# A change to a kernel

A Trainium2 kernel in Tile. Each change is traced through the code before it is run; then its result is given, and at the end why.

## The inputs

From the reference program:

~~~python
kernel_name = 'mk_xattn_seq_d2_seqx_r4_242e9b'
~~~

The reference program's inputs, by name, type and shape:

~~~text
x: float32 [2, 1024, 256]
ctx_1024: float32 [2, 64, 256]
mask_BxS2_ik0: int32 [2, 64]
L0_xattn_sa_ln_g: float32 [256]
L0_xattn_sa_ln_b: float32 [256]
L0_xattn_sa_in_w: float32 [768, 256]
L0_xattn_sa_in_b: float32 [768]
L0_xattn_sa_out_w: float32 [256, 256]
L0_xattn_sa_out_b: float32 [256]
L0_xattn_ca_q_ln_g: float32 [256]
L0_xattn_ca_q_ln_b: float32 [256]
L0_xattn_ca_kv_ln_g: float32 [256]
L0_xattn_ca_kv_ln_b: float32 [256]
L0_xattn_ca_in_w: float32 [768, 256]
L0_xattn_ca_in_b: float32 [768]
L0_xattn_ca_out_w: float32 [256, 256]
L0_xattn_ca_out_b: float32 [256]
L0_xattn_moe_ln_g: float32 [256]
L0_xattn_moe_ln_b: float32 [256]
L0_xattn_router_w: float32 [8, 256]
L0_xattn_router_b: float32 [8]
L0_xattn_e_fc1_w: float32 [8, 1024, 256]
L0_xattn_e_fc1_b: float32 [8, 1024]
L0_xattn_e_fc2_w: float32 [8, 256, 1024]
L0_xattn_e_fc2_b: float32 [8, 256]
L1_xattn_ln0_w: float32 [256]
L1_xattn_ln0_b: float32 [256]
L1_xattn_qkv_w: float32 [768, 256]
L1_xattn_sa_proj_w: float32 [256, 256]
L1_xattn_ln1_w: float32 [256]
L1_xattn_ln1_b: float32 [256]
L1_xattn_q_w: float32 [256, 256]
L1_xattn_k_w: float32 [256, 256]
L1_xattn_v_w: float32 [256, 256]
L1_xattn_ca_proj_w: float32 [256, 256]
L1_xattn_ln2_w: float32 [256]
L1_xattn_ln2_b: float32 [256]
L1_xattn_fc1_w: float32 [1024, 256]
L1_xattn_fc1_b: float32 [1024]
L1_xattn_fc2_w: float32 [256, 1024]
L1_xattn_fc2_b: float32 [256]
~~~

## The kernel

This version passes the check below. Parts that the changes do not touch are left out, as marked.

~~~python
from contextlib import ExitStack
import concourse.bass as bass
import concourse.tile as tile
from concourse import mybir
from concourse.masks import make_identity
from concourse._compat import with_exitstack
F32 = mybir.dt.float32
I32 = mybir.dt.int32
U32 = mybir.dt.uint32
AF = mybir.ActivationFunctionType
ALU = mybir.AluOpType
AX = mybir.AxisListType
PSUM = bass.MemoryType.PSUM
ENG = mybir.EngineType
P = 128
B, S, D, H, DH = 2, 1024, 256, 16, 16
SK = 64
E, DFF = 8, 1024
NT = B * S // P
TB = S // P
HP = H * 32
# ... lines 22 to 27 stand in the diff
NSLOT = 2 * B * S // 256 + E - 1
NMORE = NSLOT - E
PART = B * S
NROWS = 18 * 1024
M_TOK, M_E0, M_G0, M_G1 = range(4)
WIDE = D + 4
LNS = ["sa", "cq", "ckv", "moe", "ln0", "ln1", "ln2"]
C_LN = {n: 4 * i for i, n in enumerate(LNS)}
C_Q = [28 + 8 * i for i in range(4)]
C_K = [32 + 8 * i for i in range(4)]
# ... lines 38 to 44 left out
C_RB = 131
C_VB = 132
NCOL = 137
R_SEL = 0
NROW = 128
W_O, W_V, W_Q, W_K = 0, 512, 1024, 1536
NSELF = 2048
X_Q, NCROSS = 512, 1536
X_K, X_V, NCTX = 0, 1024, 1536
# ... lines 54 to 62 stand in the diff
    def add(self, steps, cost, **k):
        self.tasks.append(Task(steps, cost, **k))
    def advance(self, t, cell=0):
        cost = next(t.steps, None)
# ... lines 67 to 73 stand in the diff
        return cost
    def step(self, cell):
        while True:
            able = [t for t in self.tasks if t.first <= cell and self.made.issuperset(t.after)]
# ... lines 78 to 84 stand in the diff
        for t in sorted(self.tasks, key=lambda t: t.last):
            cost += max(0.0, t.left)
            most = max(most, cost / max(1, t.last - cell))
        return most
    def until(self, mark):
        for t in [t for t in self.tasks if t.mark == mark]:
            for m in t.after:
                self.until(m)
# ... lines 93 to 104 stand in the diff
    tc: tile.TileContext,
    x_in: bass.AP,
    ctx_in: bass.AP,
    mask_in: bass.AP,
# ... lines 109 to 118 left out
):
    nc = tc.nc
    const = ctx.enter_context(tc.tile_pool(name="const", bufs=1))
    wpool = ctx.enter_context(tc.tile_pool(name="wpool", bufs=1))
    small = ctx.enter_context(tc.tile_pool(name="small", bufs=2))
    psum = ctx.enter_context(tc.tile_pool(name="psum", bufs=1, space=PSUM))
    ctx.enter_context(
# ... lines 126 to 128 left out
    free = list(range(8))
    def bank():
        i = free.pop(0)
        return i, banks[:, i, :]
# ... lines 133 to 135 left out
    cols = const.tile([P, NCOL], F32, name="cols")
# ... lines 137 to 141 left out
        of, n, tag = (cross_w, NCROSS, "wc") if i % 2 else (self_w, NSELF, "ws")
# ... lines 143 to 145 left out
    nc.sync.dma_start(out=cols, in_=cols_in)
    load_x(1)
    load_attention(0)
    obs = [small.tile([P, D], F32, tag="xn", name=f"ob{i}", bufs=6) for i in range(2)]
# ... lines 150 to 155 left out
    mask_i = const.tile([1, B * SK], I32, name="mask_i")
    nc.sync.dma_start(out=mask_i, in_=mask_in)
    rw = const.tile([P, 2, E], F32, name="rw")
    nc.sync.dma_start(out=rw, in_=router_w)
    tri = const.tile([P, P], F32, name="tri")
    nc.sync.dma_start(out=tri, in_=tri_in)
    ident = const.tile([P, P], F32, name="ident")
    make_identity(nc, ident)
# ... lines 164 to 167 left out
    spread = [const.tile([P, 4, P], F32, name=f"spread{i}") for i in range(2)]
    spread_c = const.tile([P, 4, P], F32, name="spread_c")
    for t in (*spread, spread_c):
# ... lines 171 to 175 left out
    mask_f = const.tile([1, B * SK], F32, name="mask_f")
    bias_out = [const.tile([P, D], F32, name=f"bias_out{i}") for i in range(2)]
    kbd = const.tile([P, 4, B, 4 * SK], F32, name="kbd")
    vbd = const.tile([P, B, H // 2, 64], F32, name="vbd")
    nc.gpsimd.memset(kbd, 0.0)
    nc.gpsimd.memset(vbd, 0.0)
    for u in range(2):
        half = slice(SK * u, SK * (u + 1))
# ... lines 184 to 206 stand in the diff
            xns.append(xn)
        return xns
    def turned(xns):
        i, tp = bank()
        tp = tp.rearrange("p (k n) -> p k n", k=2)
        for n, xn in enumerate(xns):
            for k in range(2):
                nc.tensor.transpose(tp[:, k, n * P : (n + 1) * P], xn[:, k * P : (k + 1) * P], ident)
        return i, tp
    def affine(dst, i, tp, ln):
        c = C_LN[ln]
        for k in range(2):
            nc.scalar.activation(
                dst[:, k, :], tp[:, k, :], AF.Identity,
# ... lines 221 to 237 stand in the diff
    def add_bias(first, nt, bias):
        for t0 in range(first, first + nt, 2):
            xb = x_sb[:, t0 : t0 + 2, :]
            nc.gpsimd.tensor_tensor(xb, xb, bias.unsqueeze(1).to_broadcast([P, 2, D]), ALU.add)
    def project_task(src, w, first, t0, n):
        i, p = bank()
        p = p.rearrange("p (c d) -> p c d", d=D)
        for c in range(n):
            for k in range(2):
                nc.tensor.matmul(
                    p[:, c, :],
                    lhsT=src[:, k, (t0 + c) * P : (t0 + c + 1) * P],
# ... lines 250 to 253 left out
        xb = x_sb[:, first : first + n, :]
        nc.vector.tensor_tensor(xb, xb, p[:, :n, :], ALU.add)
        free.append(i)
        yield 2.0
    def fold_bias(i):
        w = weights[i]
        vbc = small.tile([P, 2, P], F32, tag="xn", name=f"vbc{i}", bufs=6)
        c = C_VB + 2 * i
        nc.vector.tensor_copy(vbc, cols[:, c : c + 2].unsqueeze(2).to_broadcast([P, 2, P]))
        n, pb = bank()
# ... lines 264 to 274 left out
    def compact(o, dst, sm, at):
        for j in range(4):
            nc.sync.dma_start(
                out=dst[at + DH * j : at + DH * (j + 1), :], in_=o[32 * j : 32 * j + DH, :]
# ... lines 279 to 291 left out
    def divide(dst, by):
        nc.gpsimd.tensor_tensor(dst, dst, by, ALU.mult)
    def self_attention(layer, tail, extra, when_ready):
        att = 2 * layer
        w = weights[att]
        names = f"s{layer}"
        opool = tail.enter_context(tc.tile_pool(name=f"opool{layer}", bufs=2))
        vpool = tail.enter_context(tc.tile_pool(name=f"vpool{layer}", bufs=2))
        pools = ExitStack()
        qpool = pools.enter_context(tc.tile_pool(name=f"qpool{layer}", bufs=1, side="right"))
        KS = [qpool.tile([P, S], F32, name=f"KS{layer}{i}") for i in range(NK)]
        QS = [qpool.tile([P, 512], F32, name=f"QS{layer}{i}") for i in range(4)]
        for i in range(NK):
            nc.gpsimd.tensor_copy(KS[i], cols[:, C_ONE : C_ONE + 1].to_broadcast([P, S]))
            if i < 4:
                nc.gpsimd.memset(QS[i], 0.0)
        stream, later = Stream(), {}
        def at_cell(cell, go):
            later.setdefault(cell, []).append(go)
        extra(stream, vpool, at_cell)
        ncell = 64 * B
        xT, V, ot, sums, acc = {}, {}, {}, {}, {}
        QB, mx = {}, {}
        exps = {}
        now = [-99]
        def norm(b):
            xT[b] = vpool.tile([P, 2, S], F32, tag="xT", name=f"xT_{names}{b}", bufs=1)
            yield from norm_task(
                b * TB, TB, "sa" if layer == 0 else "ln0", xT[b], f"{names}{b}"
            )
            if layer == 0:
# ... lines 323 to 325 left out
        def values(b):
            V[b] = vpool.tile([P, TB, H, VW], F32, tag="v", name=f"v_{names}{b}")
            nc.gpsimd.memset(V[b].rearrange("p c h d -> p (c h) d")[:, :, DH:], 1.0)
            for c0 in range(0, TB, 2):
                i, p = bank()
                p = p.rearrange("p (c d) -> p c d", d=D)
                for n in range(2):
                    for k in range(2):
                        nc.tensor.matmul(
                            p[:, n, :],
                            lhsT=xT[b][:, k, (c0 + n) * P : (c0 + n + 1) * P],
# ... lines 337 to 344 left out
                free.append(i)
                yield 2.0
        def project_heads(b, pair, blks, at, bias, tag):
            stage = qpool.tile(
                [P, 512 * len(blks)], F32, tag=tag, name=f"{tag}_{names}{b}{pair}{blks[0]}"
            )
            for n, blk in enumerate(blks):
                i, p = bank()
                for k in range(2):
                    nc.tensor.matmul(
                        p,
                        lhsT=w[:, at + k * D + pair * P : at + k * D + (pair + 1) * P],
                        rhs=xT[b][:, k, blk * 512 : (blk + 1) * 512],
# ... lines 358 to 360 left out
                nc.scalar.activation(
                    stage[:, 512 * n : 512 * (n + 1)], p, AF.Identity,
                    bias=cols[:, bias + pair : bias + pair + 1],
                )
                free.append(i)
                yield stage
        def spread_head(dst, stage, j, queue):
            queue.dma_start(
                out=dst[32 * (j % 4) : 32 * (j % 4) + DH, :], in_=stage[DH * j : DH * (j + 1), :]
            )
# ... lines 371 to 389 stand in the diff
            for sk in project_heads(0, 0, (0, 1), W_K, C_K[att], "stk"):
                pass
            for j in range(8):
                spread_head(QS[j // 4], sq, j, (nc.sync, nc.scalar)[j % 2])
                spread_head(KS[j // 4], sk, j, (nc.scalar, nc.sync)[j % 2])
            yield 5.2
        def add_heads(h):
            if h == 0:
                stream.add(first_heads(), 5.2, mark=("Q", 0), after=[("norm", 0)])
                return
            b, qh, g = h // 8, h // 4 % 2, h % 4
            last = 8 * h - LEAD - 4
            if qh == 0:
                first = -99 if b == 0 else 8 * (4 + 4 * b + g + 1 - NK) + 10
                stream.add(
                    keys(b, g // 2), 3.6, first=first, last=last, mark=("K", h),
                    after=[("norm", b)],
                )
            stream.add(
                queries(b, qh, g // 2), 1.8, first=8 * (h - 3) if h >= 4 else -99,
                last=last, mark=("Q", h), after=[("norm", b)],
            )
        def need_heads(h):
            if h % 2 == 0:
                if h // 4 % 2 == 0 and h > 0:
                    stream.until(("K", h))
                stream.until(("Q", h))
        def largest(h):
            mxp = spread[h % 2]
            n, mt = bank()
            for i in range(4):
                nc.tensor.transpose(mt[:, i * P : (i + 1) * P], mxp[:, i, :], ident)
            QB[h] = qpool.tile([P, 512], F32, tag="qb", name=f"qb_{names}{h}", bufs=2)
            nc.vector.tensor_tensor(QB[h], QS[h % 4], mt, ALU.subtract)
            free.append(n)
            yield 0.75
        def finish(h, cell):
            b, qh, g = h // 8, h // 4 % 2, h % 4
            if g == 0:
                ot[b, qh] = opool.tile([P, 2, 512], F32, tag="ot", name=f"ot_{names}{b}{qh}")
            if g % 2 == 0:
                sums[g // 2] = small.tile([P, 32], F32, tag="sums", name=f"sums_{names}{h}")
            sm = sums[g // 2]
            dst = ot[b, qh][:, g // 2, :]
            compact(acc.pop(h), dst, sm, 64 * (g % 2))
            if g % 2 == 1:
                by = opool.tile([P, 512], F32, tag="by", name=f"by_{names}{h}", bufs=1)
                made = []
                at_cell(cell + 1, lambda: made.append(invert(sm)))
                at_cell(cell + 2, lambda: spread_out(made[0], by))
                at_cell(cell + 3, lambda: divide(dst, by))
                if g == 3:
                    at_cell(cell + 4, lambda: project(b, qh))
        def project(b, qh):
            def go():
# ... lines 445 to 451 stand in the diff
            K = KS[(4 * b + g) % NK]
            i, sc = bank()
            if kind == "a":
                qc, kh = divmod(n, 2)
                r = slice(32 * j, 32 * j + DH)
                if h not in mx:
                    mx[h] = small.tile([P, 4, 4, 2], F32, tag="mx", name=f"mx_{names}{h}", bufs=3)
# ... lines 459 to 472 left out
            def drain():
                pt = qpool.tile([P, 512], F32, tag="p1", name=f"pt_{names}{cell}{j}", bufs=12)
                nc.scalar.activation(pt, sc, AF.Exp, scale=SCALE)
                exps[cell, j] = pt
            return i, drain
        def slot(parts):
            drains = [score(*p) for p in parts]
            for i, drain in drains[::2] + drains[1::2] if len(parts) == 4 else drains:
                drain()
                free.append(i)
        def product(cell):
            h, kc = divmod(cell, 8)
            b, g = h // 8, h % 4
            if kc == 0:
                stream.until(("values", b))
            n, o = bank()
            for c in (0, 1):
                for j in range(4):
                    nc.tensor.matmul(
                        o[32 * j : 32 * j + VW, :],
                        lhsT=V[b][:, kc + c, 4 * g + j, :],
                        rhs=exps.pop((cell + c, j)),
# ... lines 495 to 504 left out
            free.append(n)
            if kc == TB - 2:
                at_cell(cell + 4, lambda: finish(h, cell + 4))
        folded = [fold_bias(i) for i in range(2)] if layer == 0 else None
        stream.add(norm(0), 4.0, mark=("norm", 0))
        stream.until(("norm", 0))
        add_heads(0)
        need_heads(0)
        stream.add(values(0), 8.0, last=0, mark=("values", 0), after=[("norm", 0)])
# ... lines 514 to 516 left out
        stream.add(norm(1), 4.0, first=30, last=64 - LEAD - 16, mark=("norm", 1))
        for h in range(8, 16, 2):
            add_heads(h)
        stream.add(
            values(1), 8.0, first=34, last=62, mark=("values", 1),
            after=[("norm", 1)] + (["filled"] if layer == 0 else []),
        )
        owed = 0.0
        for cell in range(-LEAD, ncell + 2):
            now[0] = cell
# ... lines 527 to 535 left out
            elif s or a:
                slot(s + a)
            if ahead % 8 == 7 and has_a:
                h = ahead // 8
                nc.vector.tensor_reduce(spread[h % 2][:, :, DH::32], mx.pop(h), AX.X, ALU.max)
                stream.add(largest(h), 0.75, first=cell + 1, last=cell + 2, mark=("QB", h))
            if (cell + 1) % 8 == 0 and 0 <= cell + 1 < ncell:
                stream.until(("QB", (cell + 1) // 8))
            for go in later.pop(cell, []):
                go()
            owed = min(owed, 3.0) + max(stream.pace(cell), 0.0 if has_a and has_b else 2.0)
# ... lines 547 to 550 left out
            elif cell < 0 and cell % 2 == 0:
                continue
            most = 3.0 if cell >= 0 else 4.0
            while owed > 0.6 and most > 0.0:
                cost = stream.step(cell)
                if cost is None:
                    break
                owed -= cost
                most -= cost
        pools.close()
        return stream, later
    def context_load(layer, pool):
        w = pool.tile([P, NCTX], F32, tag="cq", name=f"w_ctx{layer}")
        nc.sync.dma_start(out=w, in_=ctx_w[layer])
        c = pool.tile([P, B, D], F32, tag="cx", name=f"ctx{layer}")
# ... lines 566 to 569 left out
        return w, c
    def context_task(layer, w, c, pool):
        att = 2 * layer + 1
        kv = pool.tile([P, 2, B * P], F32, tag="p1", name=f"kvT{layer}", bufs=4)
# ... lines 574 to 581 stand in the diff
            affine(kv, i, tp, "ckv")
        else:
            i, tp = turned([src(t) for t in range(B)])
            nc.scalar.copy(kv, tp)
            free.append(i)
        yield 1.0
        yield 0.0
        i, pk = bank()
        pk = pk.rearrange("p (g b k) -> p g b k", g=4, b=B)
        for g in range(4):
            for k in range(2):
                nc.tensor.matmul(
                    pk[:, g],
                    lhsT=w[:, X_K + k * HP + g * P : X_K + k * HP + (g + 1) * P],
                    rhs=kv[:, k, :].rearrange("p (b c) -> p b c", b=B)[:, :, :SK],
                    start=(k == 0),
                    stop=(k == 1 and layer == 0),
                )
            if layer == 1:
                nc.tensor.matmul(
                    pk[:, g], lhsT=rows[:, R_SEL : R_SEL + P],
                    rhs=mask_f.rearrange("p (b c) -> p b c", b=B), start=False, stop=True,
# ... lines 604 to 606 left out
        for g in range(4):
            for j in range(4):
                r = slice(32 * j, 32 * j + 32)
                nc.scalar.activation(
                    kbd[r, g, :, SK * j : SK * (j + 1)], pk[r, g], AF.Identity,
                    bias=cols[r, C_K[att] + g : C_K[att] + g + 1],
                )
            yield 0.3
        free.append(i)
        i, pv = bank()
        pv = pv.rearrange("p (b d) -> p b d", b=B)
        for b in range(B):
            for k in range(2):
                nc.tensor.matmul(
                    pv[:, b, :],
                    lhsT=kv[:, k, b * P : (b + 1) * P],
# ... lines 623 to 627 left out
        for u in range(2):
            half = slice(SK * u, SK * (u + 1))
            for b in range(B):
                nc.scalar.copy(
                    vbd[half, b, :, 32 * u : 32 * u + DH],
                    pv[half, b, :].rearrange("p (r v d) -> p r v d", v=2, d=DH)[:, :, u, :],
                )
# ... lines 635 to 650 stand in the diff
            for k in range(2):
                nc.tensor.matmul(
                    p,
                    lhsT=w[:, X_Q + k * HP + g * P : X_Q + k * HP + (g + 1) * P],
                    rhs=xT[:, k, :],
                    start=(k == 0),
                    stop=(k == 1),
                )
            nc.scalar.activation(
                q[:, g, :], p, AF.Identity, bias=cols[:, C_Q[att] + g : C_Q[att] + g + 1]
# ... lines 661 to 667 stand in the diff
                p = p.rearrange("p (g n) -> p g n", g=2)
                for n in range(2):
                    g = 2 * gp + n
# ... lines 671 to 677 left out
                nc.vector.tensor_reduce(
                    mxp[:, t, :].rearrange("p (j r) -> p r j", r=32)[
# ... lines 680 to 682 left out
                    AX.X,
                    ALU.max,
                )
# ... lines 686 to 692 stand in the diff
        mts = pool.tile([P, 512], F32, tag="osb", name=f"mts_{name}", bufs=2)
        nc.scalar.copy(mts, mt)
        free.append(i)
# ... lines 696 to 705 stand in the diff
            got = [bank() for _ in range(2)]
            for r in range(2):
                half = slice(64 * r, 64 * (r + 1))
# ... lines 709 to 715 left out
            for r in range(2):
                pt = pool.tile([P, 512], F32, tag="p1", name=f"pt_{name}{g}{r}", bufs=4)
                nc.scalar.activation(pt, got[r][1], AF.Exp, scale=SCALE)
                free.append(got[r][0])
                pts.append(pt)
            return pts
        def product(g, pts):
            i, o = bank()
# ... lines 724 to 731 left out
            osb = pool.tile([P, 512], F32, tag="osb", name=f"osb_{name}{g}", bufs=2)
            nc.scalar.copy(osb, o)
            free.append(i)
            return lambda: compact(osb, ot[:, g // 2, :], sums[g // 2], 64 * (g % 2))
        todo, made, by = [], {}, {}
        def turn(n, step):
            if step == 0:
                made[n] = invert(sums[n])
            elif step == 1:
                by[n] = pool.tile([P, 512], F32, tag="by", name=f"by_{name}{n}")
                spread_out(made[n], by[n])
            else:
                divide(ot[:, n, :], by[n])
        held = None
        for g in range(5):
            if g < 4:
                pts = scores(g)
            if todo:
                todo.pop(0)()
            if held is not None:
                todo.append(product(*held))
            held = (g, pts)
# ... lines 754 to 770 stand in the diff
    results = tc.dram_tile([2 * B * S + NROWS, D], F32, name="results")
    def apart(group, ins):
        tc.declare_no_dep(ins.ins, group=group, reason="distinct rows")
        tc.add_to_no_dep_group(group, ins.ins)
    def fill(t, n):
        half = t[:, 4 * (n % 2) : 4 * (n % 2) + 4, :]
        if n < 2:
            nc.gpsimd.memset(half[:, :, :], 0.0)
            nc.gpsimd.memset(half[:, :, D + M_E0], -1.0)
            nc.gpsimd.tensor_scalar(
                half[:, :, D + M_TOK], cols[:, C_FILL : C_FILL + 4], 512.0 * n, None, ALU.add
# ... lines 782 to 788 left out
            in_=half.rearrange("p n c -> p (n c)"),
        )
    def dispatch_task(unit, pool):
# ... lines 792 to 835 stand in the diff
        hots = [pool.tile([P, 4, E], F32, tag=f"hot{k}", name=f"hot{k}_{name}") for k in range(2)]
        for k in range(2):
            hot = hots[k]
            nc.vector.tensor_reduce(mx[:, k, :], lg, AX.X, ALU.max)
            nc.vector.tensor_tensor(hot, lg, mx[:, k, :].unsqueeze(2).to_broadcast(shape), ALU.is_equal)
            nc.vector.tensor_tensor(hot, hot, desc_b, ALU.mult)
# ... lines 842 to 848 stand in the diff
                    xd[:, :, D + M_E0], first, -1.0, float(E), ALU.mult, ALU.add
                )
        h0, h1 = [h.rearrange("p t e -> p e t") for h in hots]
        chosen = small.tile([P, E, 4], F32, tag="chosen", name=f"chosen_{name}")
        upto = small.tile([P, E, 4], F32, tag="upto", name=f"upto_{name}")
        before = small.tile([P, E, 4], F32, tag="before", name=f"before_{name}")
# ... lines 855 to 865 left out
            nc.vector.tensor_copy(inside, upto[:, :, 3])
        else:
            nc.vector.tensor_tensor(
# ... lines 869 to 875 stand in the diff
        nc.tensor.matmul(
            pk, lhsT=ones, rhs=before.rearrange("p e t -> p (e t)"), start=False, stop=True
        )
        ga = small.tile([P, 2, 4], F32, tag="ga", name=f"ga_{name}")
        nc.vector.tensor_tensor(ga[:, 1, :], mx[:, 1, :], mx[:, 0, :], ALU.subtract)
        nc.scalar.activation(ga[:, 1, :], ga[:, 1, :], AF.Exp)
        place = small.tile([P, E, 4], F32, tag="place", name=f"place_{name}")
        nc.vector.tensor_tensor(
            place,
            pk.rearrange("p (e t) -> p e t", e=E),
            cols[:, C_BASE : C_BASE + E].unsqueeze(2).to_broadcast([P, E, 4]),
            ALU.add,
        )
        free.append(i)
        nc.vector.tensor_scalar(ga[:, 0, :], ga[:, 1, :], 1.0, None, ALU.add)
        nc.vector.reciprocal(ga[:, 0, :], ga[:, 0, :])
        nc.vector.tensor_copy(xd[:, :, D + M_G0], ga[:, 0, :])
# ... lines 893 to 899 stand in the diff
            nc.vector.tensor_tensor(mine, hots[k], place.rearrange("p e t -> p t e"), ALU.mult)
# ... lines 901 to 907 stand in the diff
                    "sorted",
                    nc.gpsimd.indirect_dma_start(
                        out=sorted_rows[:, :],
# ... lines 911 to 916 left out
    def slots():
        i, pn = bank()
        nc.tensor.matmul(pn[:, :E], lhsT=ones, rhs=inside, start=True, stop=True)
# ... lines 920 to 926 stand in the diff
            cols[:, C_TILE : C_TILE + E].unsqueeze(1).to_broadcast([P, E, E]),
            ALU.is_gt,
        )
        nt = small.tile([P, E], F32, tag="ntl", name="ntl")
# ... lines 931 to 937 stand in the diff
            over, number.unsqueeze(2).to_broadcast(shape), upto.unsqueeze(1).to_broadcast(shape), ALU.is_ge
        )
        who = const.tile([P, NMORE], F32, name="who")
        nc.vector.tensor_reduce(who, over, AX.X, ALU.add)
        si = const.tile([P, 2, NMORE], I32, name="si")
        row = const.tile([P, NMORE], F32, name="row")
        nc.vector.tensor_scalar(row, who, float(E - 1), None, ALU.min)
        nc.vector.tensor_copy(si[:, 0, :], row)
        nc.vector.tensor_tensor(over, over, nt.unsqueeze(1).to_broadcast(shape), ALU.mult)
        nc.vector.tensor_reduce(row, over, AX.X, ALU.add)
# ... lines 948 to 956 left out
    def mixture(slotw, early):
        load_attention(2)
        pools = ExitStack()
        epool = pools.enter_context(tc.tile_pool(name="epool", bufs=2))
        rows_of, w_of = {}, dict(enumerate(early))
        si = who = None
        def number(i, s, low, top):
            return nc.values_load(
# ... lines 965 to 968 left out
                skip_runtime_bounds_check_because="made from counts that add up to 4096",
# ... lines 970 to 973 left out
        def load_rows(s):
            xs = epool.tile([P, 2, WIDE], F32, tag="xs", name=f"xs_{s}", bufs=3)
# ... lines 976 to 980 left out
        def turn(s):
            xs = rows_of.pop(s)
            i, tp = bank()
            tp = tp.rearrange("p (k n) -> p k n", k=2)
            for k in range(2):
                for h in range(2):
                    nc.tensor.transpose(
                        tp[:, k, h * P : (h + 1) * P], xs[:, h, k * P : (k + 1) * P], ident
                    )
            xT = epool.tile([P, 2, 256], F32, tag="xsT", name=f"xsT_{s}")
            affine(xT, i, tp, "moe")
            other = small.tile([P, 2], F32, tag="other", name=f"other_{s}")
# ... lines 993 to 996 left out
            to = small.tile([P, 2], U32, tag="to", name=f"to_{s}", bufs=4)
            tof = small.tile([P, 2], F32, tag="tof", name=f"tof_{s}")
            nc.vector.scalar_tensor_tensor(
                tof, other, float(B * S), xs[:, :, D + M_TOK], ALU.mult, ALU.add
            )
            nc.vector.tensor_copy(to, tof)
            gate = small.tile([P, 2], F32, tag="gate", name=f"gate_{s}", bufs=4)
# ... lines 1004 to 1006 left out
            return xT, to, gate
        def first(s, xT, between):
            w = w_of[s]
            h1 = epool.tile([P, 8, 256], F32, tag="h1", name=f"h1_s{s}")
            for f0 in range(0, 8, 2):
                i, ph = bank()
                ph = ph.rearrange("p (h n) -> p h n", n=256)
                for n in range(2):
                    for k in range(2):
                        at = W_1 + k * DFF + (f0 + n) * P
                        nc.tensor.matmul(
                            ph[:, n, :], lhsT=w[:, at : at + P], rhs=xT[:, k, :],
                            start=(k == 0), stop=(k == 1),
                        )
                for n in range(2):
                    f = f0 + n
                    nc.scalar.activation(
                        h1[:, f, :], ph[:, n, :], AF.Gelu, bias=w[:, W_B1 + f : W_B1 + f + 1]
                    )
                free.append(i)
# ... lines 1027 to 1029 left out
        def second(s, h1, to, gate):
            w = w_of.pop(s)
            i, py = bank()
# ... lines 1033 to 1055 left out
            free.append(i)
# ... lines 1057 to 1061 left out
        held = None
        for s in range(NSLOT):
            xT, to, gate = turned
            nxt = {}
            def between():
                if s + 1 < NSLOT:
                    nxt["t"] = turn(s + 1)
            h1 = first(s, xT, between)
            if s == 0:
                si, who = slots()
            if held is not None:
                second(*held)
# ... lines 1074 to 1077 left out
            held = (s, h1, to, gate)
            turned = nxt.get("t")
        second(*held)
        ys = []
        for blk in range(4):
            for k in range(2):
                y = epool.tile([P, 4, D], F32, tag="y", name=f"y_{blk}{k}", bufs=8)
                r = k * B * S + blk * 512
# ... lines 1086 to 1088 left out
                ys.append(y)
        for blk in range(4):
            xb = x_sb[:, 4 * blk : 4 * blk + 4, :]
            for k in range(2):
                nc.vector.tensor_tensor(xb, xb, ys[2 * blk + k], ALU.add)
        pools.close()
    def forward_norm(blk, hT, w2):
        yield from norm_task(4 * blk, 4, "ln2", hT, f"f{blk}")
        add_bias(4 * blk, 4, w2[:, W_B2 - W_2 : W_B2 - W_2 + D])
    def forward_task(blk, hT, w1, w2, pool):
        name = f"f{blk}"
        h1 = pool.tile([P, 8, 512], F32, tag="fh", name=f"h1_{name}")
        for f in range(8):
            i, ph = bank()
            for k in range(2):
                at = W_1 + k * DFF + f * P
                nc.tensor.matmul(
                    ph, lhsT=w1[:, at : at + P], rhs=hT[:, k, :], start=(k == 0), stop=(k == 1)
                )
            at = W_B1 - W_2 + f
            nc.scalar.activation(h1[:, f, :], ph, AF.Gelu, bias=w2[:, at : at + 1])
            free.append(i)
            yield 1.72
        for t0 in range(0, 4, 2):
            i, py = bank()
            py = py.rearrange("p (h d) -> p h d", d=D)
            for n in range(2):
                t = t0 + n
                for f in range(8):
                    nc.tensor.matmul(
                        py[:, n, :],
                        lhsT=h1[:, f, t * P : (t + 1) * P],
                        rhs=w2[:, f * D : (f + 1) * D],
# ... lines 1122 to 1126 left out
            at = 4 * blk + t0
            nc.vector.tensor_tensor(x_sb[:, at : at + 2, :], x_sb[:, at : at + 2, :], py, ALU.add)
            free.append(i)
            nc.sync.dma_start(out=out_view[:, at : at + 2, :], in_=x_sb[:, at : at + 2, :])
            yield 2.0
    def prepare(folded):
        nc.vector.tensor_copy(mask_f, mask_i)
        nc.vector.tensor_scalar(mask_f, mask_f, -1.0, 40000.0, ALU.add, ALU.mult)
        nc.vector.tensor_scalar(desc, cols[:, C_IOTA : C_IOTA + E], -1.0, float(E), ALU.mult, ALU.add)
# ... lines 1136 to 1141 stand in the diff
        w, c = context_load(layer, cpool)
        made = []
        def extra(stream, vpool, at_cell):
            if layer == 0:
# ... lines 1146 to 1148 left out
                    at_cell(n - 6, lambda n=n: fill(t, n))
                at_cell(nfill - 6, lambda: stream.made.add("filled"))
            else:
                at_cell(104, lambda: made.extend(forward_weights(vpool)))
# ... lines 1153 to 1166 stand in the diff
    def forward_weights(pool):
        w1 = pool.tile([P, W_2], F32, tag="xT", name="w_ff1", bufs=1)
        nc.sync.dma_start(out=w1, in_=ff_w[E, :, :W_2])
# ... lines 1170 to 1190 stand in the diff
    with ExitStack() as tail:
        stream, later, made = block(1, tail)
        w1, w2 = made
        fpool = tail.enter_context(tc.tile_pool(name="fpool", bufs=1, side="right"))
# ... lines 1195 to 1207 stand in the diff
    l0 = {k[len("L0_xattn_") :]: v for k, v in a.items() if k.startswith("L0_xattn_")}
    l1 = {k[len("L1_xattn_") :]: v for k, v in a.items() if k.startswith("L1_xattn_")}
    f32 = np.float32
    def heads_out(w):
# ... lines 1212 to 1251 left out
    cols = np.zeros((P, NCOL), f32)
    lns = {
        "sa": (l0["sa_ln_g"], l0["sa_ln_b"]),
        "cq": (l0["ca_q_ln_g"], l0["ca_q_ln_b"]),
        "ckv": (l0["ca_kv_ln_g"], l0["ca_kv_ln_b"]),
        "moe": (l0["moe_ln_g"], l0["moe_ln_b"]),
        "ln0": (l1["ln0_w"], l1["ln0_b"]),
        "ln1": (l1["ln1_w"], l1["ln1_b"]),
        "ln2": (l1["ln2_w"], l1["ln2_b"]),
    }
    for n, (g, b) in lns.items():
        cols[:, C_LN[n] : C_LN[n] + 2] = g.reshape(2, P).T
        cols[:, C_LN[n] + 2 : C_LN[n] + 4] = b.reshape(2, P).T
    def head_columns(bias, places):
        t = np.zeros((4, 4, 32), f32)
        if bias is not None:
            t[..., :DH] = bias.reshape(4, 4, DH)
# ... lines 1269 to 1274 left out
    cols[:, C_Q[0] : C_Q[0] + 2] = s_b[0].reshape(2, P).T
    cols[:, C_K[0] : C_K[0] + 2] = s_b[1].reshape(2, P).T
    for i, q, k in ((1, c_b[0], c_b[1]), (3, None, None)):
        cols[:, C_Q[i] : C_Q[i] + 4] = head_columns(q, lambda g: [DH + 4] if i == 3 else [])
        cols[:, C_K[i] : C_K[i] + 4] = head_columns(k, lambda g: [DH + g])
    cols[:, C_ONE] = np.arange(P) % 32 == DH
    cols[:, C_VB : C_VB + 2] = s_b[2].reshape(2, P).T
    cols[:, C_VB + 2 : C_VB + 4] = c_b[2].reshape(2, P).T
    cols[:, C_IOTA : C_IOTA + E] = np.arange(E, dtype=f32)
    cols[:, C_BASE : C_BASE + E] = PART * np.arange(E, dtype=f32)
    cols[:, C_TOK : C_TOK + NT] = P * np.arange(NT)[None, :] + np.arange(P)[:, None]
    cols[:, C_FILL : C_FILL + 4] = B * S + 4 * np.arange(P)[:, None] + np.arange(4)[None, :]
    cols[:, C_SLOT : C_SLOT + NSLOT] = np.arange(NSLOT, dtype=f32)
    cols[:, C_TILE : C_TILE + E] = 256 * np.arange(1, E + 1, dtype=f32)
    cols[:E, C_RB] = l0["router_b"]
    rows = np.zeros((1, NROW), f32)
    rows[0, R_SEL + DH + 4 : R_SEL + P : 32] = 1.0
    return {
        "x": a["x"].reshape(B * S, D),
        "ctx": a["ctx_1024"],
        "mask": a["mask_BxS2_ik0"].reshape(1, B * SK),
# ... lines 1296 to 1302 left out
        "cols": cols,
        "rows": rows,
    }
def kernel(**inputs):
# ... lines 1307 to 1309 left out
    from concourse import mybir as _mybir
# ... lines 1311 to 1328 left out
~~~

## The check

Each version is built for the chip and then run in the instruction-level simulator with its race detector on. The run must end, and the outputs must be finite and agree with the reference within bounds. A version can fail by a data race, a semaphore race, a deadlock, NaN or inf, wrong values, a read of memory that it has not written, or a refusal by the build. The simulator fills memory that was never written with NaN and refuses most reads of bytes that still belong to an earlier tile. Tile gives a tile its slot at its first write; tiles of one tag take their slots in the order in which the code first writes them, while other ready work may be reordered; a deadlock over slots is found when the kernel is built.

## Change 1, to the kernel above

~~~diff
--- before.py
+++ after.py
@@ -22,6 +22,8 @@
 SCALE = 0.25
 EPS = 1e-5
 LEAD = 10
+CELL = 2.9
+DUE = [[100, 150, 190, 999], [68, 102, 136, 999]]
 VW = 20
 NK = 5
 NPAIR = 2 * 2 * B * 2 * 2
@@ -54,9 +56,9 @@
 W_1, W_2, W_B2, W_B1 = 0, 2048, 4096, 4352
 NFF = 4360
 class Task:
-    def __init__(self, steps, cost, first=-99, last=9999, mark=None, after=()):
+    def __init__(self, steps, cost, first=-99, last=9999, mark=None, after=(), rank=0):
         self.steps, self.left, self.first, self.last = steps, cost, first, last
-        self.mark, self.after = mark, after
+        self.mark, self.after, self.rank = mark, after, rank
 class Stream:
     def __init__(self):
         self.tasks, self.made = [], set()
@@ -67,7 +69,7 @@
         if cost is None:
             self.tasks.remove(t)
             self.made.add(t.mark)
-        elif cost == 0.0:
+        elif cost <= 0.0:
             t.first = max(t.first, cell + 1)
         else:
             t.left -= cost
@@ -78,7 +80,7 @@
             if not able:
                 return None
             cost = self.advance(min(able, key=lambda t: t.last), cell)
-            if cost:
+            if cost and cost > 0.0:
                 return cost
     def pace(self, cell):
         most, cost = 0.0, 0.0
@@ -93,12 +95,24 @@
             while t in self.tasks:
                 self.advance(t)
         assert mark in self.made, mark
-    def finish(self):
-        while self.tasks:
-            able = [t for t in self.tasks if self.made.issuperset(t.after)]
-            assert able
-            for t in able:
-                self.advance(t)
+    def rest(self, later, cell, mark=None):
+        now, ready = 0.0, {}
+        while (self.tasks or later) and mark not in self.made:
+            for c in sorted(later):
+                if (c - cell) * CELL <= now:
+                    for go in later.pop(c):
+                        go()
+            tasks = [t for t in self.tasks if self.made.issuperset(t.after)]
+            able = [t for t in tasks if ready.get(t, 0.0) <= now]
+            if able:
+                t = max(able, key=lambda t: (t.rank, -t.last))
+                cost = self.advance(t)
+                if cost is not None:
+                    now += max(0.0, cost)
+                    ready[t] = now - min(0.0, cost)
+            else:
+                now = min([ready[t] for t in tasks] + [(c - cell) * CELL for c in later])
+        return now
 @with_exitstack
 def two_blocks(
     ctx: ExitStack,
@@ -184,23 +198,24 @@
         nc.gpsimd.memset(
             vbd[half].rearrange("p b r c -> p (b r) c")[:, :, 32 * u + DH : 32 * u + 32], 1.0
         )
-    def statistics(src, nt, tag):
-        st = small.tile([P, 8, 6], F32, tag="st", name=f"st_{tag}", bufs=4)
-        mv = small.tile([P, 8, 2], F32, tag="mv", name=f"mv_{tag}", bufs=6)
-        rs = small.tile([P, 8], F32, tag="rs", name=f"rs_{tag}", bufs=6)
+    def statistics(src, nt, tag, pool=small):
+        st = pool.tile([P, 8, 6], F32, tag="st", name=f"st_{tag}", bufs=4)
+        mv = pool.tile([P, 8, 2], F32, tag="mv", name=f"mv_{tag}", bufs=6)
+        rs = pool.tile([P, 8], F32, tag="rs", name=f"rs_{tag}", bufs=6)
         for t in range(nt):
             nc.vector.bn_stats(st[:, t, :], src(t))
             nc.vector.bn_aggr(mv[:, t, :], st[:, t, :])
             if t % 2 == 1:
-                yield mv, rs
+                yield -1.2
         nc.scalar.activation(rs[:, :nt], mv[:, :nt, 1], AF.Sqrt, bias=eps)
         nc.vector.reciprocal(rs[:, :nt], rs[:, :nt])
-        yield mv, rs
-    def center(src, pair, held, tag):
+        yield -1.6
+        return mv, rs
+    def center(src, pair, held, tag, pool=small):
         mv, rs = held
         xns = []
         for t in pair:
-            xn = small.tile([P, D], F32, tag="xn", name=f"xn_{tag}{t}", bufs=6)
+            xn = pool.tile([P, D], F32, tag="xn", name=f"xn_{tag}{t}", bufs=6)
             nc.vector.tensor_scalar(
                 xn, src(t), mv[:, t, 0:1], rs[:, t : t + 1], ALU.subtract, ALU.mult
             )
@@ -221,17 +236,16 @@
                 bias=cols[:, c + 2 + k : c + 3 + k], scale=cols[:, c + k : c + k + 1],
             )
         free.append(i)
-    def norm_task(first, nt, ln, dst, tag):
+    def norm_task(first, nt, ln, dst, tag, pool=small):
         def src(t):
             return x_sb[:, first + t, :]
-        for held in statistics(src, nt, tag):
-            yield 0.0
-        nxt = center(src, (0, 1), held, tag)
+        held = yield from statistics(src, nt, tag, pool)
+        nxt = center(src, (0, 1), held, tag, pool)
         for t0 in range(0, nt, 2):
-            yield 0.0
+            yield -1.0
             xns, nxt = nxt, None
             if t0 + 2 < nt:
-                nxt = center(src, (t0 + 2, t0 + 3), held, tag)
+                nxt = center(src, (t0 + 2, t0 + 3), held, tag, pool)
             i, tp = turned(xns)
             affine(dst[:, :, t0 * P : (t0 + 2) * P], i, tp, ln)
             yield 1.0
@@ -371,19 +385,19 @@
         def keys(b, pair):
             for stage in project_heads(b, pair, (0, 1), W_K, C_K[att], "stk"):
                 yield 1.72
-            yield 0.0
+            yield -1.0
             for j in range(8):
                 spread_head(KS[(4 * b + 2 * pair + j // 4) % NK], stage, j, nc.sync)
                 if j == 3:
-                    yield 0.0
+                    yield -2.0
         def queries(b, qh, pair):
             for stage in project_heads(b, pair, (qh,), W_Q, C_Q[att], "stq"):
                 yield 1.72
-            yield 0.0
+            yield -1.0
             for j in range(8):
                 spread_head(QS[2 * pair + j // 4], stage, j, nc.sync)
                 if j == 3:
-                    yield 0.0
+                    yield -2.0
         def first_heads():
             for sq in project_heads(0, 0, (0,), W_Q, C_Q[att], "stq"):
                 pass
@@ -445,7 +459,7 @@
                 for t0 in range(0, 4, 2):
                     yield from project_task(ot[b, qh], w, b * TB + 4 * qh + t0, t0, 2)
                 when_ready(b, qh, stream, now[0])
-            stream.add(go(), 4.0, last=now[0] + 4)
+            stream.add(go(), 4.0, last=now[0] + 4, rank=2 * b + qh)
         def score(kind, cell, j):
             h, n = divmod(cell, 8)
             b, g = h // 8, h % 4
@@ -574,8 +588,7 @@
         def src(t):
             return c[:, t, :]
         if layer == 0:
-            for held in statistics(src, B, "kv"):
-                yield 0.0
+            held = yield from statistics(src, B, "kv")
             xns = center(src, range(B), held, "kv")
             yield 0.0
             i, tp = turned(xns)
@@ -635,16 +648,16 @@
         free.append(i)
         yield 0.5
     CROSS = 30.0
-    def cross_task(layer, b, qh, pool):
+    def cross_task(layer, b, qh, pool, alone):
         att = 2 * layer + 1
         w = weights[att]
         first = b * TB + 4 * qh
         name = f"c{layer}{b}{qh}"
         xT = pool.tile([P, 2, 512], F32, tag="cx", name=f"xT_{name}")
-        yield from norm_task(first, 4, "cq" if layer == 0 else "ln1", xT, name)
+        yield from norm_task(first, 4, "cq" if layer == 0 else "ln1", xT, name, small if alone else pool)
         if layer == 0:
             add_bias(first, 4, bias_out[1])
-        yield 0.0
+        yield -1.4
         q = pool.tile([P, 4, 512], F32, tag="cq", name=f"q_{name}")
         for g in range(4):
             i, p = bank()
@@ -661,7 +674,7 @@
             )
             free.append(i)
             yield 1.72
-        mxp = spread_c
+        mxp = spread_c if alone else spread[0]
         for gp in range(2):
             for t in range(4):
                 i, p = bank()
@@ -686,7 +699,7 @@
                 free.append(i)
                 if t % 2 == 1:
                     yield 2.0
-        yield 0.0
+        yield -1.5
         i, mt = bank()
         for t in range(4):
             nc.tensor.transpose(mt[:, t * P : (t + 1) * P], mxp[:, t, :], ident)
@@ -696,10 +709,10 @@
         for g in range(4):
             nc.gpsimd.tensor_tensor(q[:, g, :], q[:, g, :], mts, ALU.subtract)
         yield 1.0
-        yield 0.0
+        yield -2.6
         ot = pool.tile([P, 2, 512], F32, tag="cx", name=f"ot_{name}")
         sums = [
-            small.tile([P, 32], F32, tag="sumc", name=f"sums_{name}{n}") for n in range(2)
+            pool.tile([P, 32], F32, tag="sumc", name=f"sums_{name}{n}", bufs=2) for n in range(2)
         ]
         def scores(g):
             pts = []
@@ -754,17 +767,17 @@
             yield 2.1
         todo.pop(0)()
         turn(0, 0)
-        yield 0.0
+        yield -2.4
         turn(0, 1)
-        yield 0.0
+        yield -2.4
         turn(1, 0)
         divide(ot[:, 0, :], by[0])
-        yield 0.0
+        yield -2.4
         turn(1, 1)
-        yield 0.0
+        yield -2.6
         divide(ot[:, 1, :], by[1])
         for t0 in range(0, 4, 2):
-            yield 0.0
+            yield -1.4
             yield from project_task(ot, w, first + t0, t0, 2)
     inside = const.tile([P, E], F32, name="inside")
     sorted_rows = tc.dram_tile([NROWS, WIDE], F32, name="sorted_rows")
@@ -792,44 +805,38 @@
         name = f"m{unit}"
         def src(t):
             return x_sb[:, 4 * unit + t, :]
-        for held in statistics(src, 4, name):
-            yield 0.0
-        mv, rs = held
+        mv, rs = yield from statistics(src, 4, name)
         xd = pool.tile([P, 4, WIDE], F32, tag="dx", name=f"xd_{name}")
         for t in range(4):
             nc.vector.tensor_scalar(
                 xd[:, t, :D], src(t), mv[:, t, 0:1], rs[:, t : t + 1], ALU.subtract, ALU.mult
             )
         lg = small.tile([P, 4, E], F32, tag="lg", name=f"lg_{name}")
+        yield -1.8
+        hT = pool.tile([P, 2, 512], F32, tag="dh", name=f"hT_{name}")
         for t0 in range(0, 4, 2):
-            yield 0.0
             i, tp = turned([xd[:, t0 + n, :D] for n in range(2)])
-            hT = pool.tile([P, 2, 256], F32, tag="dh", name=f"hT_{name}{t0}")
-            affine(hT, i, tp, "moe")
-            yield 1.0
-            yield 0.0
-            i, pl = bank()
-            for k in range(2):
-                nc.tensor.matmul(
-                    pl[:E, :256], lhsT=rw[:, k, :], rhs=hT[:, k, :], start=(k == 0), stop=(k == 1)
-                )
-            lT = pool.tile([P, 256], F32, tag="dl", name=f"lT_{name}{t0}")
-            nc.scalar.activation(
-                lT[:E, :], pl[:E, :256], AF.Identity, bias=cols[:E, C_RB : C_RB + 1]
-            )
-            free.append(i)
-            yield 1.0
-            yield 0.0
-            i, pt = bank()
-            for n in range(2):
-                nc.tensor.transpose(
-                    pt[:, n * E : (n + 1) * E], lT[:E, n * P : (n + 1) * P], ident[:E, :E]
-                )
-            nc.vector.tensor_copy(
-                lg[:, t0 : t0 + 2, :].rearrange("p t e -> p (t e)"), pt[:, : 2 * E]
-            )
-            free.append(i)
-            yield 0.5
+            affine(hT[:, :, t0 * P : (t0 + 2) * P], i, tp, "moe")
+        yield 2.0
+        yield -1.8
+        i, pl = bank()
+        for k in range(2):
+            nc.tensor.matmul(
+                pl[:E, :], lhsT=rw[:, k, :], rhs=hT[:, k, :], start=(k == 0), stop=(k == 1)
+            )
+        lT = pool.tile([P, 512], F32, tag="dh", name=f"lT_{name}")
+        nc.scalar.activation(lT[:E, :], pl[:E, :], AF.Identity, bias=cols[:E, C_RB : C_RB + 1])
+        free.append(i)
+        yield 0.9
+        yield -1.0
+        i, pt = bank()
+        for n in range(4):
+            nc.tensor.transpose(
+                pt[:, n * E : (n + 1) * E], lT[:E, n * P : (n + 1) * P], ident[:E, :E]
+            )
+        nc.vector.tensor_copy(lg.rearrange("p t e -> p (t e)"), pt[:, : 4 * E])
+        free.append(i)
+        yield 0.5
         shape = [P, 4, E]
         desc_b = desc.unsqueeze(1).to_broadcast(shape)
         mx = small.tile([P, 2, 4], F32, tag="mx2", name=f"mx2_{name}")
@@ -842,7 +849,7 @@
             first = small.tile([P, 4], F32, tag="first", name=f"first_{name}{k}")
             nc.vector.tensor_reduce(first, hot, AX.X, ALU.max)
             nc.vector.tensor_tensor(hot, desc_b, first.unsqueeze(2).to_broadcast(shape), ALU.is_equal)
-            yield 0.0
+            yield -1.0
             if k == 0:
                 nc.vector.scalar_tensor_tensor(lg, hot, -3.0e38, lg, ALU.mult, ALU.add)
                 nc.vector.tensor_scalar(
@@ -869,7 +876,7 @@
                 before, before, inside.unsqueeze(2).to_broadcast([P, E, 4]), ALU.add
             )
             nc.vector.tensor_tensor(inside, inside, upto[:, :, 3], ALU.add)
-        yield 0.0
+        yield -1.2
         i, pk = bank()
         pk = pk[:, : E * 4]
         nc.tensor.matmul(pk, lhsT=tri, rhs=chosen.rearrange("p e t -> p (e t)"), start=True, stop=False)
@@ -893,7 +900,7 @@
         nc.vector.tensor_tensor(xd[:, :, D + M_G1], ga[:, 1, :], ga[:, 0, :], ALU.mult)
         nc.vector.tensor_copy(xd[:, :, D + M_TOK], cols[:, C_TOK + 4 * unit : C_TOK + 4 * unit + 4])
         yield 0.6
-        yield 0.0
+        yield -1.5
         at = small.tile([P, 2, 4], U32, tag="at", name=f"at_{name}")
         for k in range(2):
             mine = small.tile([P, 4, E], F32, tag="mine", name=f"mine_{name}{k}")
@@ -901,7 +908,7 @@
             atf = small.tile([P, 4], F32, tag="atf", name=f"atf_{name}{k}")
             nc.vector.tensor_reduce(atf, mine, AX.X, ALU.add)
             nc.vector.tensor_copy(at[:, k, :], atf)
-            yield 0.0
+            yield -0.5
         for t in range(4):
             for k in range(2):
                 apart(
@@ -920,7 +927,7 @@
         count = small.tile([P, E], F32, tag="count", name="count")
         nc.vector.tensor_copy(count, pn[:, :E])
         free.append(i)
-        has = small.tile([P, E, E], F32, tag="has", name="has")
+        has = small.tile([P, E, E], F32, tag="xn", name="has", bufs=6)
         nc.vector.tensor_tensor(
             has,
             count.unsqueeze(2).to_broadcast([P, E, E]),
@@ -931,7 +938,7 @@
         nc.vector.tensor_reduce(nt, has, AX.X, ALU.add)
         upto = small.tile([P, E], F32, tag="ntu", name="ntu")
         nc.vector.tensor_tensor_scan(upto, ones[:, :E], nt, 0.0, ALU.mult, ALU.add)
-        over = small.tile([P, NMORE, E], F32, tag="over", name="over", bufs=1)
+        over = small.tile([P, NMORE, E], F32, tag="xn", name="over", bufs=6)
         shape = [P, NMORE, E]
         number = cols[:, C_SLOT : C_SLOT + NMORE]
         nc.vector.tensor_tensor(
@@ -1136,6 +1143,7 @@
         for i, (n, pb) in enumerate(folded):
             nc.vector.tensor_copy(bias_out[i], pb)
             free.append(n)
+    lastpool = ExitStack()
     def block(layer, tail):
         cpool = tail.enter_context(tc.tile_pool(name=f"cpool{layer}", bufs=1))
         dpool = tail.enter_context(tc.tile_pool(name=f"dpool{layer}", bufs=1))
@@ -1153,14 +1161,21 @@
             stream.add(context_task(layer, w, c, cpool), 9.0, last=30, mark="context")
         def when_ready(b, qh, stream, cell):
             n = 2 * b + qh
+            pool, after = cpool, ["context"]
+            if layer == 0 and n == 3:
+                pool = lastpool.enter_context(
+                    tc.tile_pool(name="lastpool", bufs=1, side="right")
+                )
+            elif n > 0:
+                after = [("cross", n - 1)]
             stream.add(
-                cross_task(layer, b, qh, cpool), CROSS, first=cell + 1, last=cell + 34,
-                mark=("cross", n), after=[("cross", n - 1) if n > 0 else "context"],
+                cross_task(layer, b, qh, pool, pool is cpool), CROSS, first=cell + 1, last=DUE[layer][n],
+                mark=("cross", n), after=after, rank=n,
             )
             if layer == 0:
                 stream.add(
-                    dispatch_task(n, dpool), 7.0, last=cell + 40, mark=("dispatch", n),
-                    after=[("cross", n), "filled"],
+                    dispatch_task(n, dpool), 7.0, last=DUE[layer][n] + 6, mark=("dispatch", n),
+                    after=[("cross", n), "filled"] + ([("dispatch", n - 1)] if n else []), rank=n,
                 )
         stream, later = self_attention(layer, tail, extra, when_ready)
         return stream, later, made
@@ -1170,21 +1185,14 @@
         w2 = pool.tile([P, NFF - W_2], F32, tag="v", name="w_ff2")
         nc.sync.dma_start(out=w2, in_=ff_w[E, :, W_2:])
         return w1, w2
-    def rest(stream, later):
-        cell = 64 * B + 2
-        while later:
-            for go in later.pop(cell, []):
-                go()
-            for n in range(2):
-                stream.step(cell)
-            cell += 1
-        stream.finish()
     with ExitStack() as outer:
         tail = ExitStack()
         stream, later, _ = block(0, tail)
+        stream.rest(later, 64 * B + 2, ("cross", 3))
+        lastpool.close()
         slotw = outer.enter_context(tc.tile_pool(name="slotw", bufs=3, side="right"))
         early = [expert_weights(slotw, s, s) for s in range(2)]
-        rest(stream, later)
+        stream.rest(later, 64 * B + 2)
         tail.close()
         mixture(slotw, early)
     load_attention(3)
@@ -1195,13 +1203,14 @@
         for blk in range(4):
             hT = fpool.tile([P, 2, 512], F32, tag="fx", name=f"hT_f{blk}", bufs=4)
             stream.add(
-                forward_norm(blk, hT, w2), 3.0, mark=("ready", blk), after=[("cross", blk)]
+                forward_norm(blk, hT, w2), 3.0, mark=("ready", blk), after=[("cross", blk)],
+                rank=blk,
             )
             stream.add(
                 forward_task(blk, hT, w1, w2, fpool), 28.0, mark=("forward", blk),
-                after=[("ready", blk)] + ([("forward", blk - 1)] if blk else []),
-            )
-        rest(stream, later)
+                after=[("ready", blk)] + ([("forward", blk - 1)] if blk else []), rank=blk,
+            )
+        stream.rest(later, 64 * B + 2)
 def _layout(inputs):
     import numpy as np
     a = {k: np.asarray(v) for k, v in inputs.items()}
~~~

### Trace

1. The hunks, in order.
- `CELL`, `DUE`, `Task.rank`: host-side scheduling numbers.
- `advance`/`step`: negative costs act as the old `0.0`.
- `finish` becomes `rest(later, cell, mark)`, which can stop at a mark.
- `statistics`, `center`, `norm_task`: a `pool` argument for tags `st`, `mv`, `rs`, `xn`; `(mv, rs)` is returned.
- `keys`, `queries`, `project`, `context_task`: yield values and rank only.
- `cross_task`: `alone`; `mxp` is `spread[0]` when not alone; `sumc` moves from `small` to `pool`, bufs 2.
- `dispatch_task`: one `hT` [P,2,512] and one `lT` [P,512], both tag `dh` in `dpool` (bufs 1); router matmul 512 wide; four transposes.
- `has`, `over`: move to tag `xn`, bufs 6.
- `when_ready`: layer 0, n=3 uses the new right-side `lastpool` and waits only for "context"; dispatches are chained; deadlines come from `DUE`.
- Tail: `rest` up to ("cross", 3), `lastpool.close()`, `slotw`, `rest` again.

2. Do the generators still hand over values? `held = yield from statistics(...)` receives `return mv, rs` after the Sqrt and the reciprocal. `advance` ends a task only on `None`, and `statistics` yields -1.2 and -1.6. In `step`, a negative cost sets `first = cell + 1` and the loop moves to the next task. `(mv, rs)` reaches `center` complete.

3. Tag `dh` in dispatch: how many slots? `dpool` is opened with `bufs=1`, and neither `hT` nor `lT` passes `bufs`, so they share one slot of 2×512×4 = 4096 bytes per partition. For unit 0:
- `affine(hT[:, :, 0:256])` and `affine(hT[:, :, 256:512])` write hT on ScalarE.
- Two matmuls read `hT[:, k, :]` into `pl[:E, :]`.
- The activation writes `lT[:E, :]` from `pl`.

Does lT's first write wait on something that needs lT? hT is released when both matmuls finish. They need only hT, `rw` and bank `pl`. The activation depends on them anyway through `pl`, so the slot is free when it is wanted.

The next unit's hT needs lT released, which happens after the four transposes. `[("dispatch", n - 1)]` in `after` places all of unit n-1 in the code before unit n, so two dispatches cannot interleave on the single slot.

4. Shapes and banks in dispatch. `turned` gives `tp` [P,2,256], matching the slice `hT[:, :, t0*P:(t0+2)*P]`. The matmul output is 8 partitions × 512 fp32, which is 2 KiB; the Trainium skill, "PSUM — Partial Sum Buffer", allows one bank of that size per matmul. `start=(k == 0)` opens a single group in `pl`. The transposes write `pt[:, 0:8]` to `pt[:, 24:32]` from `lT[:8, n*128:(n+1)*128]`, all written by the activation. The copy reads `pt[:, :32]` into `lg` (4×8 = 32). Each bank is appended to `free` before the next yield.

5. Who else writes `spread[0]` when cross 3 uses it? In self-attention, `spread[h % 2]` is last written for h=14 and read by `largest(14)`. `stream.until(("QB", 14))` forces that read at cell 111.

`when_ready(1, 1)` comes later. The last `product` is at cell 126 (h=15, kc=6). It schedules `finish` four cells after `cell`, and `finish` schedules `project` four more, near cell 134. The loop runs to `ncell + 2` = 130 exclusive, so this fires inside `rest`, after `pools.close()`.

Do stale columns matter? Self-attention wrote `[:, :, DH::32]`, columns 16, 48, 80, 112. The cross task writes through `"p (j r) -> p r j"`. The host places key ones at `DH + g` for g = 0..3, so the cross columns are r = 16..19. 42-47 context The exact index lines (680 to 682) are left out. The other columns hold the initial fill applied to `(*spread, spread_c)` alike.

Layer 1 self-attention then inherits maxima in r = 17..19. `QB = QS - mt` puts them in rows 17..19 of each quadrant. `KS` starts as `C_ONE` (1 only at row 16), and `spread_head` writes rows 0..15, so KS rows 17..19 are zero. Finite stale values contribute nothing to the scores.

6. Does running cross 3 beside cross 2 share a buffer? Cross 3 takes `cx`, `cq`, `osb`, `p1`, `by`, `sumc`, `st`, `mv`, `rs` and `xn` from `lastpool`, and its own `mxp`. `kbd`, `vbd` and `w` are read only. Its x rows are 12..15, against 8..11 for cross 2. Tag `cx` has one slot: xT is last read by the q matmuls, before `ot` is first written. `invert` is left out, so its temporaries cannot be counted.

7. `sumc`: two tiles per cross task, bufs 2. In `cpool` the crosses are chained by `("cross", n - 1)`, so at most 2 are live. In layer 1, `pool` stays `cpool` for every n.

8. Pool order on the right side. `qpool0` closes before step 5's `when_ready` enters `lastpool`. `rest` stops once ("cross", 3) is in `made`, so every use of `lastpool` is traced before `close()`. `slotw` opens afterwards.

Space of `lastpool` in bytes per partition: cx 4096, cq 8192, osb 4096, p1 8192, by 2048, xn 6144, st 768, mv 384, rs 192, sumc 256, total 34368. The closed `qpool` held KS 20480, QS 8192, p1 24576, qb 4096, stk 4096 and stq 2048, total 63488, so `lastpool` fits in the freed room. `dpool` grows from dh 2048 + dl 1024 to 4096, and `cpool` by 256. `small` loses `has` (512), `over` (NMORE = 15, 480) and `sumc` (256), which is 1248. The net change is about +32 bytes. The full total cannot be formed.

9. `has` (256 bytes) and `over` (480 bytes) fit the 1024-byte `xn` slot. They are written inside `slots()` at s=0 of the mixture, after all layer-0 tasks. One of six slots is live at a time. Lines 949 to 956 are left out.

10. Does `rest` terminate? A `later` entry added during a pass fires on a later pass. If nothing is able, `now` jumps to the smallest ready time or due cell. Every `after` mark belongs to a task already added or one that `later` leads to, except "filled", which a `later` entry puts in `made`. The second call restarts `now` at 0 with `later` empty, since `project(1, 1)` was its last entry.

11. Slot pressure in `small` under the new order. During the tail, cross 2, a dispatch and, in layer 1, `forward_norm` use `small`.
- A 4-tile `norm_task` holds at most 4 `xn` tiles and one `st`, `mv` and `rs`.
- Dispatch centres into `xd` and uses no `xn`.
- In layer 1, rank order can overlap a cross norm with `forward_norm`. Each holds 2 `xn` across its `-1.0` yield. The running one adds 2 more, giving 6, and then transposes its first pair. A third norm parked at the same time would exceed 6.
- Rank favours the highest block, and several `forward_norm` tasks may be able together in `rest`. With blocks 2, 1 and 0 each parked at 2, all 6 slots are held. Block 2's next `center` is then traced before the transposes that free its pair. That centre runs on VectorE and waits for the oldest slot; the transposes run on TensorE and do not depend on it. The slot frees, so no cycle forms.

12. Weighing. No fault follows from the printed lines. The remaining risks are, first, a slot deadlock from the reordered tail (`xn` at 6 of 6, and the unseen `invert` temporaries with two crosses running), and second, SBUF space at a peak that cannot be summed. The riskiest new access is `spread[0]` as `mxp`. It is closed by `stream.until(("QB", (cell + 1) // 8))`, which puts the last self-attention read earlier, and by the zero KS rows 17..19. The version is expected to pass.

Verdict before the run: it passes the check (chance of passing: 66 in 100).

### Result

The version read memory that it had not written, or went out of bounds.

~~~text
OOBError: RegAP byte_offset=19169280 out of bounds for memref sorted_rows_125 with byte size max_offset=19169280
~~~

## Trying a fix

`sorted_rows` holds `NROWS` = 18432 rows of `WIDE` = 260 fp32, 1040 bytes each, so 19169280 is both its end and the start of row 18432: a slot's row number is too large. `slots()` derives row numbers from `inside`, whose counts must add up to 4096. They fall short because the change's `rest` loops while `mark not in self.made`. `project` adds its task without a mark, so `advance` has already put `None` in `made`. The second layer-0 call has `mark=None` and returns at once; at least dispatch 3, which waits for ("cross", 3), is dropped. Unused slots then number past the fill rows, likely to 16384 + 8*256 = 18432. Layer 1's last `rest` would likewise drop its forward tasks. The test inside `rest` must treat a missing mark as no stop; that mends both calls.

~~~diff
--- before.py
+++ after.py
@@ -98,5 +98,5 @@
     def rest(self, later, cell, mark=None):
         now, ready = 0.0, {}
-        while (self.tasks or later) and mark not in self.made:
+        while (self.tasks or later) and (mark is None or mark not in self.made):
             for c in sorted(later):
                 if (c - cell) * CELL <= now:
~~~

Both unmarked calls now run until tasks and `later` are empty, so all four dispatches feed `inside` before `slots()`, and the forward tasks write their outputs. The call with ("cross", 3) stops as before. The patch itself writes no new tile, but code that the failing version never traced now enters the build with its tiles: the rest of layer 0 beside `slotw`, and in layer 1 the overlapping norms on six `xn` slots and the forward tasks. A slot deadlock there is the main remaining risk; a pass is more likely. Chance of passing: 84 in 100.

The patched version passed the check.

The run confirms the cause and cures the fault: unmarked calls drain every task. The slot deadlock that the forecast feared did not appear. The path from short counts to row 18432 was a guess at left-out lines, marked likely, and the run does not prove it. The patched version was not run on a chip. Nothing of the change is given up, no order is added, and no other place needs mending.

## Why change 1 failed

The rule comes from the code: one value cannot mean "no stop mark" and also be a member of the set tested. Before the change, `finish` tested only `while self.tasks`, so the same member was harmless. A chip would be harmed too (not run): the missing dispatch is absent from the program, as is every `forward_task` with its store to `out_view`.

The trace in hindsight. Step 10 went wrong. It asked "Does `rest` terminate?" and stated "The second call restarts `now` at 0 with `later` empty", assuming that the loop body runs without evaluating the loop condition for the default mark. Step 2 read `advance` ("ends a task only on `None`") and passed over `self.made.add(t.mark)` in the same branch. That line, the default of `Task` and the unmarked `stream.add(go(), 4.0, ...)` are all printed.

Step 9's "after all layer-0 tasks" is false for the failing version: dispatch 3 at least was dropped before `slots()`. Step 5's "this fires inside `rest`" holds for layer 0 only. In layer 1 the only call has no mark and returns at once, so the `later` entries from cell 130 on never fire, and `project(1, 1)` and the cross task that follows it are missing as well. Step 11 counted `xn` slots for `forward_norm` tasks that this version never traces. The byte sums of step 8 recount correctly (34368 and 63488). Step 12's "No fault follows from the printed lines" is false, since the loop condition that drops the tasks is printed in the diff. The slot and space risks of step 12 were not faults; the patched version keeps those lines and traces the dropped tasks as well.

To carry over. When a change gives a host-side scheduling loop an optional stop mark, evaluate the loop condition for the default value at each call, and check whether that default can already be in the set it is tested against. Ask whether the loop drains every task, not only whether it ends.
